# A change to a kernel

A Trainium2 kernel in raw Bass. Each change is traced through the code before it is run; then its result is given, and at the end why.

## The inputs

The reference program's inputs, by name, type and shape:

~~~text
L0_attn_x: float32 [8, 256, 128]
L0_attn_Wq: float32 [128, 128]
L0_attn_Wk: float32 [128, 128]
L0_attn_Wv: float32 [128, 128]
L0_ffn_Wg: float32 [128, 8]
L0_ffn_W1: float32 [8, 128, 512]
L0_ffn_b1: float32 [8, 512]
L0_ffn_W2: float32 [8, 512, 128]
L0_ffn_b2: float32 [8, 128]
L0_c: float32 [8, 128]
L0_wmod: float32 [128, 768]
L1_attn_W_qkv: float32 [384, 128]
L1_attn_b_qkv: float32 [384]
L1_attn_W_out: float32 [128, 128]
L1_attn_b_out: float32 [128]
L1_ffn_Wr: float32 [128, 8]
L1_ffn_br: float32 [8]
L1_ffn_W1: float32 [8, 128, 512]
L1_ffn_b1: float32 [8, 512]
L1_ffn_W2: float32 [8, 512, 128]
L1_ffn_b2: float32 [8, 128]
L1_c: float32 [8, 128]
L1_wmod: float32 [128, 768]
~~~

## The kernel

This version passes the check below. Parts that the changes do not touch are left out, as marked.

~~~python
import math
from contextlib import ExitStack
import concourse.bass as bass
from concourse import mybir
ALU = mybir.AluOpType
ACT = mybir.ActivationFunctionType
AX_X = mybir.AxisListType.X
F32 = mybir.dt.float32
BF16 = mybir.dt.bfloat16
I32 = mybir.dt.int32
P = 128
B = 8
T = 256
D = 128
N = B * T
NT = N // P
TB = T // P
E = 8
FF = 512
FC = FF // P
HEADS = 16
HD = D // HEADS
HP = HEADS // 2
BL = 64
NB = T // BL
VW = 2 * HD + 1
TOPK = 2
CAP = (N * 2 // E, math.ceil(1.2 * N / E))
NJ = [-(-c // P) for c in CAP]
ROWS = N + 4 * P
BITS = 30
ATT_SCALE = float(D) ** -0.5
LOC_SCALE = float(HD) ** -0.5
EPS = 1e-5
NEG = -1e30
LOOK = 3
def adaln_moe_kernel(nc, a, out):
    with ExitStack() as ctx:
        def sb(name, shape, dt=F32):
            return ctx.enter_context(nc.sbuf_tensor(name, shape, dt))
        def sem(name):
            return ctx.enter_context(nc.semaphore(name))
        bank = [ctx.enter_context(nc.psum_tensor(f"bank{i}", [P, 512], F32)) for i in range(8)]
        h_dram = [nc.dram_tensor(f"h_rows{l}", [ROWS, D], F32).ap() for l in range(2)]
        y_dram = [nc.dram_tensor(f"y_rows{l}", [ROWS, D], F32).ap() for l in range(2)]
        mod_dram = [nc.dram_tensor(f"mod_rows{l}", [B, 4 * D], F32).ap() for l in range(2)]
        ident = sb("ident", [P, P])
# ... lines 48 to 50 left out
        same = sb("same", [P, P], BF16)
        before = sb("before", [P, P], BF16)
        causal = sb("causal", [P, 3 * P])
        iota_row = sb("iota_row", [P, P], BF16)
        tile_no = sb("tile_no", [P, E, NT], BF16)
        part_no = sb("part_no", [P, 1])
        spare = sb("spare", [P, 4])
        nspare = sb("nspare", [P, 4])
        minus_half = sb("minus_half", [P, TB])
        head_mask = sb("head_mask", [P, HEADS])
        zeros = sb("zeros", [P, 4, D])
        vec_rows = sb("vec_rows", [P, P])
        vec_cols = sb("vec_cols", [P, P])
        B1C, BQC, CC = (0, E * FC), 2 * E * FC, (2 * E * FC + 3, 2 * E * FC + 3 + B)
        wmod = [sb(f"wmod{l}", [D, 6 * D]) for l in range(2)]
        w_att = sb("w_att", [D, 3, D])
        w_qkv = sb("w_qkv", [P, 3, D])
        w_qkvT = sb("w_qkvT", [D, 3, D])
        w_out = sb("w_out", [P, D])
        w_outT = sb("w_outT", [D, D])
        w_outT2 = sb("w_outT2", [D // 2, 2, D])
        b_out = sb("b_out", [P, D])
        bo_row = sb("bo_row", [P, D])
# ... lines 74 to 84 left out
        GA, SB_, CB, GB = range(4)
# ... lines 86 to 104 left out
        arena = sb("arena", [P, 2 * NB * HP * 2 * BL])
        q_mask = arena[:, :].rearrange("p (a n h k q) -> p a n h k q", a=2, n=NB, h=HP, k=2)
        hid = arena[:, 0:4096].rearrange("p (a c t) -> p a c t", a=2, c=FC)
        onehot = arena[:, 4096:6144].bitcast(BF16).rearrange("p (a i t) -> p a i t", a=2, i=NT)
        xg = arena[:, 6144:6144 + LOOK * 512].rearrange("p (a j d) -> p a j d", a=LOOK, j=4)
        v_grp = sb("v_grp", [P, 2, NB, 2, HP // 2, VW])
        o_blk = sb("o_blk", [P, 2, D // 2])
# ... lines 112 to 117 left out
        top8 = sb("top8", [P, NT, E])
        val = sb("val", [P, E, NT])
        valT = sb("valT", [P, P])
        junk = sb("junk", [P, P])
        cand = sb("cand", [P, 1], I32)
        cand_x = sb("cand_x", [P, 1], I32)
        step_i = sb("step_i", [P, BITS + 1], I32)
        step_f = sb("step_f", [P, BITS + 1])
        clear = sb("clear", [P, 1], I32)
        count = sb("count", [P, 1], BF16)
        cnt2 = sb("cnt2", [P, 2])
        cnt_b = sb("cnt_b", [P, 2, P], BF16)
        thr_b = sb("thr_b", [P, P])
        above = sb("above", [P, P], BF16)
        equal = sb("equal", [P, P], BF16)
        room = sb("room", [P, P])
        pos = sb("pos", [P, P])
        fits = sb("fits", [P, P])
        chosen = sb("chosen", [P, P])
        hi = sb("hi", [P, P])
        lo = sb("lo", [P, E, NT])
        gate_p = sb("gate_p", [P, 3, P], BF16)
        gate_r = sb("gate_r", [P, 2, P])
        slot_rhs = sb("slot_rhs", [P, P, 6, 4], BF16)
        slot = sb("slot", [P, 2, 6, 4])
        row_f = sb("row_f", [P, 2, 4])
        row_g = sb("row_g", [P, 2, 4])
# ... lines 145 to 151 left out
        s_wmod_in = sem("s_wmod_in")
        s_watt_in = sem("s_watt_in")
        s_wqkv_in = sem("s_wqkv_in")
        s_vec_in = sem("s_vec_in")
        s_bout_in = sem("s_bout_in")
# ... lines 157 to 166 left out
        s_scat = sem("s_scat")
        s_x_out = sem("s_x_out")
        s_zero_set = sem("s_zero_set")
        s_const_set = sem("s_const_set")
        s_vecT_done = sem("s_vecT_done")
        s_vecT_ready = sem("s_vecT_ready")
        s_ec_ready = sem("s_ec_ready")
# ... lines 174 to 178 left out
        s_wT_done = sem("s_wT_done")
        s_wT_ready = sem("s_wT_ready")
        s_bo_done = sem("s_bo_done")
        s_mv_ready = [sem(f"s_mv_ready{i}") for i in range(4)]
        s_rstd_ready = [sem(f"s_rstd_ready{i}") for i in range(4)]
        s_z_ready = sem("s_z_ready")
        s_tz_done = sem("s_tz_done")
# ... lines 186 to 193 left out
        s_qk_ready = sem("s_qk_ready")
        s_v_ready = sem("s_v_ready")
# ... lines 196 to 218 left out
        s_ex_in = sem("s_ex_in")
        s_ex_ready = sem("s_ex_ready")
        s_val_ready = sem("s_val_ready")
        s_valT_done = sem("s_valT_done")
        s_count_ready = sem("s_count_ready")
        s_total_done = sem("s_total_done")
        s_thr_ready = sem("s_thr_ready")
        s_thrT_done = sem("s_thrT_done")
        s_mask_ready = sem("s_mask_ready")
        s_prefix_done = sem("s_prefix_done")
        s_hot_ready = sem("s_hot_ready")
        s_slot_done = sem("s_slot_done")
# ... lines 231 to 243 left out
            def link(ins):
                n[0] += 1
                ins.then_inc(done, 1)
                eng.wait_ge(done, n[0])
# ... lines 248 to 256 left out
        def _(sp):
# ... lines 258 to 263 left out
                         a["L1_attn_b_qkv"].rearrange("(c p) -> c p", p=P)).then_inc(s_vec_in, 16)
            xs = a["L0_attn_x"].rearrange("b (t p) d -> p (b t) d", p=P)
            sp.dma_start(x[:, 0:4, :], xs[:, 0:4, :]).then_inc(s_x_in[0], 16)
            sp.dma_start(wmod[0][:], a["L0_wmod"]).then_inc(s_wmod_in, 16)
            for i, n in enumerate(("Wq", "Wk", "Wv")):
                sp.dma_start(w_att[:, i, :], a[f"L0_attn_{n}"]).then_inc(s_watt_in, 16)
            for q in range(1, 4):
                sp.dma_start(x[:, 4 * q:4 * q + 4, :], xs[:, 4 * q:4 * q + 4, :]).then_inc(s_x_in[q], 16)
            sp.dma_start(wmod[1][:], a["L1_wmod"]).then_inc(s_wmod_in, 16)
            sp.dma_start(w_gate[0][:], a["L0_ffn_Wg"]).then_inc(s_gate_in, 16)
            sp.dma_start(w_gate[1][:], a["L1_ffn_Wr"]).then_inc(s_gate_in, 16)
            sp.dma_start(b_gate[:], a["L1_ffn_br"].rearrange("(o e) -> o e", o=1).partition_broadcast(P)
# ... lines 276 to 318 left out
        def _(pool):
            link = chain(pool, s_pool_c)
            g = nc.gpsimd
            g.memset(zeros[:].rearrange("p a d -> p (a d)"), 0.0).then_inc(s_zero_set, 1)
            link(g.memset(ident[:], 0.0))
            link(g.affine_select(out=ident[:], in_=ident[:], compare_op=ALU.not_equal, fill=1.0, base=0,
                                 pattern=[[-1, P]], channel_multiplier=1))
            g.memset(ones[:], 1.0)
            g.memset(minus_half[:], -0.5)
            link(g.memset(ones_b[:], 1.0))
            g.iota(iota_row[:], [[1, P]], base=0, channel_multiplier=0, allow_small_or_imprecise_dtypes=True)
            g.iota(tile_no[:], [[0, E], [1, NT]], base=0, channel_multiplier=0, allow_small_or_imprecise_dtypes=True)
            g.iota(part_no[:], [[0, 1]], base=0, channel_multiplier=1, allow_small_or_imprecise_dtypes=True)
            g.iota(spare[:], [[P, 4]], base=N, channel_multiplier=1, allow_small_or_imprecise_dtypes=True)
            g.iota(nspare[:], [[-P, 4]], base=-N, channel_multiplier=-1, allow_small_or_imprecise_dtypes=True)
            for k in range(BITS):
                g.memset(step_f[:, k:k + 1], float(2 ** (BITS - 1 - k)))
            g.memset(step_f[:, BITS:BITS + 1], 0.0)
            link(g.memset(v_grp[:].rearrange("p a n h j c -> p (a n h j c)"), 0.0))
            for k in range(2):
                link(g.memset(v_grp[BL * k:BL * k + BL, :, :, k, :, 2 * HD:VW].rearrange("p a n j c -> p (a n) (j c)"),
# ... lines 340 to 355 left out
            link(g.affine_select(out=head_mask[:], in_=head_mask[:], compare_op=ALU.is_ge, fill=0.0, base=HD - 1,
                                 pattern=[[HD, HEADS]], channel_multiplier=-1))
            g.memset(ones[:, 0:1], 1.0).then_inc(s_const_set, 1)
            def pow_(u):
                n, b = u // B, u % B
                pool.wait_ge(s_mv_ready[n], b + 1)
                g.tensor_tensor(rstd[:, n, TB * b:TB * b + TB], var_eps[:, n, TB * b:TB * b + TB],
                                minus_half[:], ALU.pow).then_inc(s_rstd_ready[n], 1)
            def h2_(l, b):
                u = B * l + b
                pool.wait_ge(s_z2_ready, u + 1)
                if u >= 2:
                    pool.wait_ge(s_h2_out[b % 2], 16 * (u // 2))
                if u >= 2:
                    pool.wait_ge(s_t2_done, u - 1)
                pool.wait_ge(s_mod_in[l], 16)
                hb = h2[:, b % 2]
                cb = mod_b[l][:, b:b + 1, CB, :].to_broadcast([P, TB, D])
                sh = mod_b[l][:, b:b + 1, SB_, :].to_broadcast([P, TB, D])
                link(g.tensor_tensor(z2[:, b % 2], z2[:, b % 2], cb, ALU.mult))
                g.tensor_tensor(hb, z2[:, b % 2], sh, ALU.add).then_inc(s_h2_ready, 1)
# ... lines 377 to 386 left out
            def gather(l, e):
                if e == 0:
                    pool.wait_ge(s_h2_out[0], 16 * B // 2 * (l + 1))
                    pool.wait_ge(s_h2_out[1], 16 * B // 2 * (l + 1))
                    pool.wait_ge(s_zero_y, 16 * 2 * (1 + ROWS // (4 * P)))
                pool.wait_ge(s_idx_ready, E * l + e + 1)
                if E * l + e >= LOOK:
                    pool.wait_ge(s_tg_done, E * l + e + 1 - LOOK)
                for j in range(NJ[l]):
                    m = slot_rows(l, j)
                    g.indirect_dma_start(out=xg[0:m, e % LOOK, j, :], out_offset=None, in_=h_dram[l],
                                         in_offset=bass.IndirectOffsetOnAxis(ap=row_idx[0:m, e, j:j + 1], axis=0)
                                         ).then_inc(s_gath[e % LOOK], 16)
            def scatter(l, e):
                pool.wait_ge(s_o_ready, E * l + e + 1)
                if E * l + e >= 1:
                    pool.wait_ge(s_scat, 16 * scat_count(l, e))
                for j in range(NJ[l]):
                    m = slot_rows(l, j)
                    g.indirect_dma_start(out=y_dram[l],
                                         out_offset=bass.IndirectOffsetOnAxis(ap=row_idx[0:m, e, j:j + 1], axis=0),
                                         in_=o_e[0:m, e % 2, j, :], in_offset=None, compute_op=ALU.add
                                         ).then_inc(s_scat, 16)
            for st in range(B + 6):
                if 0 <= st - 5 < B:
                    h2_(0, st - 5)
                if 0 <= st - 4 < B:
                    pow_(B + st - 4)
                if 0 <= st < B:
                    pow_(st)
            for e in range(-LOOK, E):
                if e + LOOK < E:
                    gather(0, e + LOOK)
                if e >= 0:
                    scatter(0, e)
            for st in range(B + 6):
                if 0 <= st - 5 < B:
                    h2_(1, st - 5)
# ... lines 425 to 427 left out
                    qm_(st - 1)
                if 0 <= st - 4 < B:
                    pow_(3 * B + st - 4)
            for e in range(-LOOK, E):
                if e + LOOK < E:
                    gather(1, e + LOOK)
                if e >= 0:
                    scatter(1, e)
        @block.scalar
        def _(act):
            g = nc.scalar
            link = chain(act, s_act_c)
            act.wait_ge(s_vecT_ready, 1)
            g.activation(silu_t[:], vec_cols[:, CC[0]:CC[0] + 2 * B].rearrange("p (l b) -> p l b", l=2),
                         ACT.Exp, scale=-1.0).then_inc(s_ec_ready, 1)
# ... lines 443 to 478 left out
            def h2T_(u):
                act.wait_ge(s_t2_done, u + 1)
                if u >= 2:
                    act.wait_ge(s_lg_done, u - 1)
                g.copy(h2T[:, u % 2, :], bank[7][:, 0:T]).then_inc(s_h2T_ready, 1)
            def experts(l, fn):
                for e in range(-1, E):
                    u = E * l + e + 1
                    if e + 1 < E:
                        w = CAP[l]
                        act.wait_ge(s_tg_done, u + 1)
                        if u >= 2:
                            act.wait_ge(s_f1_done, FC * (u - 1))
                        g.copy(xgT[:, (e + 1) % 2, 0:w], bank[6][:, 0:w]).then_inc(s_xgT_ready, 1)
                        if u >= 2:
                            act.wait_ge(s_f2_done, u - 1)
                        for c in range(FC):
                            act.wait_ge(s_f1_done, FC * u + c + 1)
                            k = B1C[l] + FC * (e + 1) + c
                            g.activation(hid[:, (e + 1) % 2, c, 0:w], bank[c % 2][:, 0:w], fn,
                                         bias=vec_cols[:, k:k + 1]).then_inc(s_hid_ready, 1)
            for st in range(B + 6):
# ... lines 501 to 510 left out
                if 0 <= st - 5 < B:
                    h2T_(st - 5)
            act.wait_ge(s_lg_ready, B)
            g.activation(ex[:], lg[:], ACT.Exp, scale=-1.0).then_inc(s_ex_ready, 1)
            experts(0, ACT.Gelu)
            def vg_(b):
                act.wait_ge(s_lv_done, b + 1)
                if b >= 2:
                    act.wait_ge(s_lpv_done, NB * (b - 1))
                for k in range(2):
                    r = slice(BL * k, BL * k + BL)
# ... lines 522 to 559 left out
        def _(pe):
            g = nc.tensor
            def transposes(dst, srcs):
                c = 0
                for src in srcs:
                    m, k = src.shape[1], src.shape[0]
                    ins = g.transpose(dst[0:m, c:c + k], src, ident[0:k, 0:k])
                    c += k
                return ins
            pe.wait_ge(s_const_set, 1)
            pe.wait_ge(s_vec_in, 16 * 5)
            rows = CC[1] + B
            transposes(bank[0], [vec_rows[0:rows, :]]).then_inc(s_vecT_done, 1)
# ... lines 573 to 646 left out
            def search(l):
                pe.wait_ge(s_val_ready, l + 1)
                transposes(bank[0], [val[:].rearrange("p e i -> p (e i)")]).then_inc(s_valT_done, 1)
                for k in range(BITS):
                    pe.wait_ge(s_count_ready, BITS * l + k + 1)
                    g.matmul(bank[2][:, 0:1], same[:], count[:], start=True, stop=True).then_inc(s_total_done, 1)
                pe.wait_ge(s_thr_ready, l + 1)
                transposes(bank[3], [thr_b[:]]).then_inc(s_thrT_done, 1)
                pe.wait_ge(s_mask_ready, l + 1)
                pb = bank[0]
                for k, m in enumerate((above, equal)):
                    c = pb[:, k * P:(k + 1) * P]
                    g.matmul(c, upper[:], m[:], start=True, stop=False)
                    g.matmul(c, cnt_b[:, k, :], before[:], start=False, stop=True)
                g.matmul(pb[:, 2 * P:3 * P], cnt_b[:, 0, :], same[:], start=True, stop=True
                         ).then_inc(s_prefix_done, 1)
            def slots(l, e):
                u = E * l + e
                pe.wait_ge(s_hot_ready, u + 1)
                if u >= 2:
                    pe.wait_ge(s_slot_free, u - 1)
                for i in range(NT):
                    ins = g.matmul(bank[4 + e % 2][:, 0:24], onehot[:, e % 2, i, :],
                                   slot_rhs[:, e * NT + i].rearrange("p q j -> p (q j)"),
                                   start=(i == 0), stop=(i == NT - 1))
                ins.then_inc(s_slot_done, 1)
            def tg(l, e):
                u = E * l + e
                r = e % LOOK
                before_ = sum(NJ[ll] for ll in range(l + 1) for ee in range(E)
                              if ee % LOOK == r and (ll < l or ee <= e))
                pe.wait_ge(s_gath[r], 16 * before_)
                if u >= 1:
                    pe.wait_ge(s_xgT_ready, u)
                transposes(bank[6], [xg[0:slot_rows(l, j), r, j, :] for j in range(NJ[l])]).then_inc(s_tg_done, 1)
            def f1(l, e):
                u = E * l + e
                pe.wait_ge(s_w1_in[l], 16)
                pe.wait_ge(s_xgT_ready, u + 1)
                for c in range(FC):
                    if FC * u + c >= 2:
                        pe.wait_ge(s_hid_ready, FC * u + c - 1)
                    g.matmul(bank[c % 2][:, 0:CAP[l]], w1[l][:, e, c * P:(c + 1) * P], xgT[:, e % 2, 0:CAP[l]],
                             start=True, stop=True).then_inc(s_f1_done, 1)
            def f2(l, e):
                u = E * l + e
                pe.wait_ge(s_w2_in[l], 16)
                if u >= 2:
                    pe.wait_ge(s_o_ready, u - 1)
                pe.wait_ge(s_hid_ready, FC * (u + 1))
                for j in range(NJ[l]):
                    m = slot_rows(l, j)
                    for c in range(FC):
                        ins = g.matmul(bank[2 + e % 2][0:m, j * D:(j + 1) * D], hid[:, e % 2, c, j * P:j * P + m],
                                       w2[l][:, e, c, :], start=(c == 0), stop=(c == FC - 1))
                ins.then_inc(s_f2_done, 1)
            def experts(l):
                for e in range(-LOOK, E):
                    if 0 <= e + 1 < E:
                        tg(l, e + 1)
                        f1(l, e + 1)
                    if e + LOOK < E:
                        slots(l, e + LOOK)
                    if e >= 0:
                        f2(l, e)
            for st in range(B + 5):
                if 0 <= st - 5 < B:
                    t2(0, st - 5)
# ... lines 715 to 723 left out
                    tz(st)
                if 0 <= st - 2 < B:
                    tp(st - 2)
            pe.wait_ge(s_wqkv_in, 32)
            pe.wait_ge(s_qk_ready, B)
            pe.wait_ge(s_v_ready, B)
            transposes(bank[2], [w_qkv[:, i, :] for i in range(3)] + [w_out[:]]).then_inc(s_wT_done, 1)
            transposes(bank[3], [w_out[:, 0:D // 2], w_out[:, D // 2:D]]).then_inc(s_wT_done, 1)
            pe.wait_ge(s_wT_ready, 1)
            g.matmul(bank[1][:, 0:D], vec_cols[:, BQC + 2:BQC + 3].to_broadcast([P, P]), w_outT[:],
                     start=True, stop=True).then_inc(s_bo_done, 1)
            search(0)
            experts(0)
            def k_(b):
# ... lines 738 to 819 left out
        def _(dve):
# ... lines 821 to 913 left out
            def values_sigmoid():
                dve.wait_ge(s_ex_ready, 1)
                link(g.tensor_scalar(ex[:], ex[:], 1.0, None, ALU.add))
                link(g.reciprocal(val[:].rearrange("p e i -> p i e"), ex[:]))
# ... lines 918 to 943 left out
                link(g.scalar_tensor_tensor(out=val[:].rearrange("p e i -> p i e"), in0=tmp_a[:], scalar=-1.0,
                                            in1=ex[:], op0=ALU.add, op1=ALU.add))
            def search(l):
                g.memset(junk[:, 0:1], 0.0).then_inc(s_val_ready, 1)
                if l == 0:
                    link(g.tensor_copy(step_i[:], step_f[:]))
                link(g.tensor_copy(cand[:], step_i[:, 0:1]))
                dve.wait_ge(s_valT_done, l + 1)
                link(g.tensor_copy(valT[:], bank[0][:, 0:P]))
                thr = cand[:].bitcast(F32)
                for k in range(BITS):
                    g.tensor_scalar(junk[:], valT[:], thr, None, ALU.is_ge, ALU.add, accum_out=count[:]
                                    ).then_inc(s_count_ready, 1)
                    link(g.tensor_tensor(cand_x[:], cand[:], step_i[:, k + 1:k + 2], ALU.bitwise_xor))
                    dve.wait_ge(s_total_done, BITS * l + k + 1)
                    link(g.tensor_scalar(clear[:], bank[2][:, 0:1], float(CAP[l]), step_f[:, k:k + 1],
                                         ALU.is_lt, ALU.mult))
                    link(g.tensor_tensor(cand[:], cand_x[:], clear[:], ALU.bitwise_xor))
                g.tensor_scalar(thr_b[:], ones[:], thr, None, ALU.mult).then_inc(s_thr_ready, 1)
                link(g.tensor_scalar(junk[:], valT[:], thr, None, ALU.is_gt, ALU.add, accum_out=cnt2[:, 0:1]))
                link(g.tensor_scalar(junk[:], valT[:], thr, None, ALU.is_equal, ALU.add, accum_out=cnt2[:, 1:2]))
                for k in range(2):
                    g.tensor_scalar(cnt_b[:, k, :], ones_b[:], cnt2[:, k:k + 1], None, ALU.mult)
                v2 = val[:].rearrange("p e i -> p (e i)")
                link(g.tensor_copy(gate_p[:, 0, :], v2))
                link(g.tensor_tensor(gate_r[:, 0, :], v2, gate_p[:, 0, :], ALU.subtract))
                link(g.tensor_copy(gate_p[:, 1, :], gate_r[:, 0, :]))
                link(g.tensor_tensor(gate_r[:, 1, :], gate_r[:, 0, :], gate_p[:, 1, :], ALU.subtract))
                link(g.tensor_copy(gate_p[:, 2, :], gate_r[:, 1, :]))
                dve.wait_ge(s_thrT_done, l + 1)
                g.tensor_tensor(above[:], v2, bank[3][:, 0:P], ALU.is_gt)
                g.tensor_tensor(equal[:], v2, bank[3][:, 0:P], ALU.is_equal).then_inc(s_mask_ready, 1)
                dve.wait_ge(s_prefix_done, l + 1)
                n_above, n_equal = bank[0][:, 0:P], bank[0][:, P:2 * P]
                link(g.tensor_scalar(room[:], bank[0][:, 2 * P:3 * P], -1.0, float(CAP[l]), ALU.mult, ALU.add))
                link(g.tensor_tensor(pos[:], n_equal, room[:], ALU.min))
                link(g.tensor_tensor(fits[:], n_equal, room[:], ALU.is_lt))
                link(g.tensor_tensor(pos[:], n_above, pos[:], ALU.add))
                link(g.tensor_tensor(chosen[:], equal[:], fits[:], ALU.mult))
                link(g.tensor_tensor(chosen[:], chosen[:], above[:], ALU.add))
                link(g.tensor_scalar(hi[:], pos[:], float(P), None, ALU.is_ge))
                for k in (2, 3):
                    link(g.scalar_tensor_tensor(out=hi[:], in0=pos[:], scalar=float(k * P), in1=hi[:],
                                                op0=ALU.is_ge, op1=ALU.add))
                link(g.scalar_tensor_tensor(out=lo[:].rearrange("p e i -> p (e i)"), in0=hi[:], scalar=-float(P),
                                            in1=pos[:], op0=ALU.mult, op1=ALU.add))
                for j in range(4):
                    ins = g.scalar_tensor_tensor(out=slot_rhs[:, :, 0, j], in0=hi[:], scalar=float(j), in1=chosen[:],
                                                 op0=ALU.is_equal, op1=ALU.mult)
                link(ins)
                g.tensor_scalar(slot_rhs[:, :, 1, :], slot_rhs[:, :, 0, :], part_no[:, 0:1], None, ALU.mult)
                cols = [tile_no[:].rearrange("p e i -> p (e i)")] + [gate_p[:, k, :] for k in range(3)]
                for k, c in enumerate(cols):
                    ins = g.tensor_tensor(slot_rhs[:, :, 2 + k, :], slot_rhs[:, :, 0, :],
                                          c.unsqueeze(2).to_broadcast([P, P, 4]), ALU.mult)
                link(ins)
            def onehots(l, e):
                u = E * l + e
                if u >= 2:
                    dve.wait_ge(s_slot_done, u - 1)
                for i in range(NT):
                    ins = g.tensor_scalar(onehot[:, e % 2, i, :], iota_row[:], lo[:, e, i:i + 1], None, ALU.is_equal)
                ins.then_inc(s_hot_ready, 1)
            def slot_info(l, e):
                u = E * l + e
                k = e % 2
                dve.wait_ge(s_slot_done, u + 1)
                if l == 1:
                    dve.wait_ge(s_scat, 16 * scat_count(l, 0))
# ... lines 1013 to 1040 left out
                                          ALU.mult)
                ins.then_inc(s_o_ready, 1)
            def experts(l):
                for e in range(-LOOK, E):
                    if e + LOOK < E:
                        onehots(l, e + LOOK)
                        slot_info(l, e + LOOK)
                    if e >= 0:
                        expert_out(l, e)
            for st in range(B + 6):
                if st == 1:
                    modulation()
# ... lines 1053 to 1063 left out
                    lg_(0, st - 5)
                if 0 <= st - 3 < B:
                    layer_stats(B + st - 3)
            dve.wait_ge(s_wT_done, 2)
            g.tensor_copy(w_qkvT[:].rearrange("p k d -> p (k d)"), bank[2][:, 0:3 * D])
            g.tensor_copy(w_outT2[:].rearrange("p k d -> p (k d)"), bank[3][0:D // 2, 0:2 * D])
            g.tensor_copy(w_outT[:], bank[2][:, 3 * D:4 * D]).then_inc(s_wT_ready, 1)
            dve.wait_ge(s_bo_done, 1)
            dve.wait_ge(s_bout_in, 16)
            g.tensor_tensor(bo_row[:], bank[1][:, 0:D], b_out[:], ALU.add)
            values_sigmoid()
            search(0)
            experts(0)
            def lqk_(b):
                dve.wait_ge(s_qkv_done, B + b + 1)
                if b >= 2:
                    dve.wait_ge(s_ls_done, NB * (b - 1))
# ... lines 1081 to 1143 left out
_OUT = ((B, T, D), "float32")
def kernel(**inputs):
# ... lines 1146 to 1151 left out
    for name, value in inputs.items():
        arr = _np.ascontiguousarray(value)
        arrays[f"in_{name}"] = arr
        aps[name] = nc.dram_tensor(f"in_{name}", arr.shape, _mybir.dt.from_np(arr.dtype), kind="ExternalInput").ap()
    out = nc.dram_tensor("out_x", _OUT[0], _mybir.dt.from_np(_np.dtype(_OUT[1])), kind="ExternalOutput").ap()
# ... lines 1157 to 1160 left out
~~~

## The check

Each version is built for the chip and then run in the instruction-level simulator with its race detector on. The run must end, and the outputs must be finite and agree with the reference within bounds. A version can fail by a data race, a semaphore race, a deadlock, NaN or inf, wrong values, a read of memory that it has not written, or a refusal by the build. The simulator fills memory that was never written with NaN and refuses most reads of bytes that still belong to an earlier tile.

## Change 1, to the kernel above

~~~diff
--- before.py
+++ after.py
@@ -28,7 +28,8 @@
 CAP = (N * 2 // E, math.ceil(1.2 * N / E))
 NJ = [-(-c // P) for c in CAP]
 ROWS = N + 4 * P
-BITS = 30
+ROUNDS = 15
+TRY = 3
 ATT_SCALE = float(D) ** -0.5
 LOC_SCALE = float(HD) ** -0.5
 EPS = 1e-5
@@ -51,9 +52,8 @@
         same = sb("same", [P, P], BF16)
         before = sb("before", [P, P], BF16)
         causal = sb("causal", [P, 3 * P])
-        iota_row = sb("iota_row", [P, P], BF16)
-        tile_no = sb("tile_no", [P, E, NT], BF16)
-        part_no = sb("part_no", [P, 1])
+        iota_t = sb("iota_t", [P, P, NT], BF16)
+        hi_no = sb("hi_no", [P, 4])
         spare = sb("spare", [P, 4])
         nspare = sb("nspare", [P, 4])
         minus_half = sb("minus_half", [P, TB])
@@ -62,7 +62,8 @@
         vec_rows = sb("vec_rows", [P, P])
         vec_cols = sb("vec_cols", [P, P])
         B1C, BQC, CC = (0, E * FC), 2 * E * FC, (2 * E * FC + 3, 2 * E * FC + 3 + B)
-        wmod = [sb(f"wmod{l}", [D, 6 * D]) for l in range(2)]
+        wmod_2 = sb("wmod_2", [D, 2, 6 * D])
+        wmod = [wmod_2[:, l, :] for l in range(2)]
         w_att = sb("w_att", [D, 3, D])
         w_qkv = sb("w_qkv", [P, 3, D])
         w_qkvT = sb("w_qkvT", [D, 3, D])
@@ -105,7 +106,7 @@
         arena = sb("arena", [P, 2 * NB * HP * 2 * BL])
         q_mask = arena[:, :].rearrange("p (a n h k q) -> p a n h k q", a=2, n=NB, h=HP, k=2)
         hid = arena[:, 0:4096].rearrange("p (a c t) -> p a c t", a=2, c=FC)
-        onehot = arena[:, 4096:6144].bitcast(BF16).rearrange("p (a i t) -> p a i t", a=2, i=NT)
+        onehot = arena[:, 4096:6144].bitcast(BF16).rearrange("p (a t i) -> p a t i", a=2, i=NT)
         xg = arena[:, 6144:6144 + LOOK * 512].rearrange("p (a j d) -> p a j d", a=LOOK, j=4)
         v_grp = sb("v_grp", [P, 2, NB, 2, HP // 2, VW])
         o_blk = sb("o_blk", [P, 2, D // 2])
@@ -119,12 +120,14 @@
         val = sb("val", [P, E, NT])
         valT = sb("valT", [P, P])
         junk = sb("junk", [P, P])
-        cand = sb("cand", [P, 1], I32)
-        cand_x = sb("cand_x", [P, 1], I32)
-        step_i = sb("step_i", [P, BITS + 1], I32)
-        step_f = sb("step_f", [P, BITS + 1])
+        cand = sb("cand", [P, TRY], I32)
+        cand_x = sb("cand_x", [P, TRY], I32)
+        step_i = sb("step_i", [P, ROUNDS + 1, TRY], I32)
+        step_f = sb("step_f", [P, ROUNDS + 1, TRY])
+        cap_t = sb("cap_t", [P, 2, TRY])
+        fails = sb("fails", [P, TRY])
         clear = sb("clear", [P, 1], I32)
-        count = sb("count", [P, 1], BF16)
+        count = sb("count", [P, TRY], BF16)
         cnt2 = sb("cnt2", [P, 2])
         cnt_b = sb("cnt_b", [P, 2, P], BF16)
         thr_b = sb("thr_b", [P, P])
@@ -134,11 +137,11 @@
         pos = sb("pos", [P, P])
         fits = sb("fits", [P, P])
         chosen = sb("chosen", [P, P])
-        hi = sb("hi", [P, P])
-        lo = sb("lo", [P, E, NT])
-        gate_p = sb("gate_p", [P, 3, P], BF16)
+        hi = sb("hi", [P, E, NT])
+        lo = sb("lo", [P, E, NT], BF16)
+        aux = sb("aux", [P, P, 5], BF16)
         gate_r = sb("gate_r", [P, 2, P])
-        slot_rhs = sb("slot_rhs", [P, P, 6, 4], BF16)
+        slot_rhs = wmod_2[:].rearrange("p l k -> p (l k)").bitcast(BF16).rearrange("p (t q j) -> p t q j", q=6, j=4)
         slot = sb("slot", [P, 2, 6, 4])
         row_f = sb("row_f", [P, 2, 4])
         row_g = sb("row_g", [P, 2, 4])
@@ -167,6 +170,7 @@
         s_scat = sem("s_scat")
         s_x_out = sem("s_x_out")
         s_zero_set = sem("s_zero_set")
+        s_ident_set = sem("s_ident_set")
         s_const_set = sem("s_const_set")
         s_vecT_done = sem("s_vecT_done")
         s_vecT_ready = sem("s_vecT_ready")
@@ -179,6 +183,7 @@
         s_wT_done = sem("s_wT_done")
         s_wT_ready = sem("s_wT_ready")
         s_bo_done = sem("s_bo_done")
+        s_bo_ready = sem("s_bo_ready")
         s_mv_ready = [sem(f"s_mv_ready{i}") for i in range(4)]
         s_rstd_ready = [sem(f"s_rstd_ready{i}") for i in range(4)]
         s_z_ready = sem("s_z_ready")
@@ -219,6 +224,8 @@
         s_ex_in = sem("s_ex_in")
         s_ex_ready = sem("s_ex_ready")
         s_val_ready = sem("s_val_ready")
+        s_step_set = sem("s_step_set")
+        s_gate_ready = sem("s_gate_ready")
         s_valT_done = sem("s_valT_done")
         s_count_ready = sem("s_count_ready")
         s_total_done = sem("s_total_done")
@@ -264,12 +271,12 @@
                          a["L1_attn_b_qkv"].rearrange("(c p) -> c p", p=P)).then_inc(s_vec_in, 16)
             xs = a["L0_attn_x"].rearrange("b (t p) d -> p (b t) d", p=P)
             sp.dma_start(x[:, 0:4, :], xs[:, 0:4, :]).then_inc(s_x_in[0], 16)
-            sp.dma_start(wmod[0][:], a["L0_wmod"]).then_inc(s_wmod_in, 16)
+            sp.dma_start(wmod[0], a["L0_wmod"]).then_inc(s_wmod_in, 16)
             for i, n in enumerate(("Wq", "Wk", "Wv")):
                 sp.dma_start(w_att[:, i, :], a[f"L0_attn_{n}"]).then_inc(s_watt_in, 16)
             for q in range(1, 4):
                 sp.dma_start(x[:, 4 * q:4 * q + 4, :], xs[:, 4 * q:4 * q + 4, :]).then_inc(s_x_in[q], 16)
-            sp.dma_start(wmod[1][:], a["L1_wmod"]).then_inc(s_wmod_in, 16)
+            sp.dma_start(wmod[1], a["L1_wmod"]).then_inc(s_wmod_in, 16)
             sp.dma_start(w_gate[0][:], a["L0_ffn_Wg"]).then_inc(s_gate_in, 16)
             sp.dma_start(w_gate[1][:], a["L1_ffn_Wr"]).then_inc(s_gate_in, 16)
             sp.dma_start(b_gate[:], a["L1_ffn_br"].rearrange("(o e) -> o e", o=1).partition_broadcast(P)
@@ -319,21 +326,20 @@
         def _(pool):
             link = chain(pool, s_pool_c)
             g = nc.gpsimd
+            link(g.memset(ident[:], 0.0))
+            g.affine_select(out=ident[:], in_=ident[:], compare_op=ALU.not_equal, fill=1.0, base=0,
+                            pattern=[[-1, P]], channel_multiplier=1).then_inc(s_ident_set, 1)
+            link(g.memset(minus_half[:], -0.5))
             g.memset(zeros[:].rearrange("p a d -> p (a d)"), 0.0).then_inc(s_zero_set, 1)
-            link(g.memset(ident[:], 0.0))
-            link(g.affine_select(out=ident[:], in_=ident[:], compare_op=ALU.not_equal, fill=1.0, base=0,
-                                 pattern=[[-1, P]], channel_multiplier=1))
             g.memset(ones[:], 1.0)
-            g.memset(minus_half[:], -0.5)
             link(g.memset(ones_b[:], 1.0))
-            g.iota(iota_row[:], [[1, P]], base=0, channel_multiplier=0, allow_small_or_imprecise_dtypes=True)
-            g.iota(tile_no[:], [[0, E], [1, NT]], base=0, channel_multiplier=0, allow_small_or_imprecise_dtypes=True)
-            g.iota(part_no[:], [[0, 1]], base=0, channel_multiplier=1, allow_small_or_imprecise_dtypes=True)
+            g.iota(iota_t[:], [[1, P], [0, NT]], base=0, channel_multiplier=0, allow_small_or_imprecise_dtypes=True)
+            g.iota(hi_no[:], [[1, 4]], base=-64, channel_multiplier=0, allow_small_or_imprecise_dtypes=True)
+            g.iota(aux[:, :, 0], [[0, P]], base=0, channel_multiplier=1, allow_small_or_imprecise_dtypes=True)
+            g.iota(aux[:, :, 1].rearrange("p (e i) -> p e i", e=E), [[0, E], [1, NT]], base=0, channel_multiplier=0,
+                   allow_small_or_imprecise_dtypes=True)
             g.iota(spare[:], [[P, 4]], base=N, channel_multiplier=1, allow_small_or_imprecise_dtypes=True)
             g.iota(nspare[:], [[-P, 4]], base=-N, channel_multiplier=-1, allow_small_or_imprecise_dtypes=True)
-            for k in range(BITS):
-                g.memset(step_f[:, k:k + 1], float(2 ** (BITS - 1 - k)))
-            g.memset(step_f[:, BITS:BITS + 1], 0.0)
             link(g.memset(v_grp[:].rearrange("p a n h j c -> p (a n h j c)"), 0.0))
             for k in range(2):
                 link(g.memset(v_grp[BL * k:BL * k + BL, :, :, k, :, 2 * HD:VW].rearrange("p a n j c -> p (a n) (j c)"),
@@ -356,6 +362,23 @@
             link(g.affine_select(out=head_mask[:], in_=head_mask[:], compare_op=ALU.is_ge, fill=0.0, base=HD - 1,
                                  pattern=[[HD, HEADS]], channel_multiplier=-1))
             g.memset(ones[:, 0:1], 1.0).then_inc(s_const_set, 1)
+            def steps():
+                for r in range(ROUNDS):
+                    for k in range(TRY):
+                        g.memset(step_f[:, r, k:k + 1], float((TRY - k) * 4 ** (ROUNDS - 1 - r)))
+                for l in range(2):
+                    g.memset(cap_t[:, l, :], float(CAP[l]))
+                g.memset(step_f[:, ROUNDS, :], 0.0).then_inc(s_step_set, 1)
+            def gate_parts(l):
+                pool.wait_ge(s_val_ready, l + 1)
+                if l == 1:
+                    pool.wait_ge(s_slot_done, E)
+                v2 = val[:].rearrange("p e i -> p (e i)")
+                link(g.tensor_copy(aux[:, :, 2], v2))
+                link(g.tensor_tensor(gate_r[:, 0, :], v2, aux[:, :, 2], ALU.subtract))
+                link(g.tensor_copy(aux[:, :, 3], gate_r[:, 0, :]))
+                link(g.tensor_tensor(gate_r[:, 1, :], gate_r[:, 0, :], aux[:, :, 3], ALU.subtract))
+                g.tensor_copy(aux[:, :, 4], gate_r[:, 1, :]).then_inc(s_gate_ready, 1)
             def pow_(u):
                 n, b = u // B, u % B
                 pool.wait_ge(s_mv_ready[n], b + 1)
@@ -408,17 +431,20 @@
                                          in_=o_e[0:m, e % 2, j, :], in_offset=None, compute_op=ALU.add
                                          ).then_inc(s_scat, 16)
             for st in range(B + 6):
+                if st == 4:
+                    steps()
                 if 0 <= st - 5 < B:
                     h2_(0, st - 5)
                 if 0 <= st - 4 < B:
                     pow_(B + st - 4)
                 if 0 <= st < B:
                     pow_(st)
-            for e in range(-LOOK, E):
-                if e + LOOK < E:
-                    gather(0, e + LOOK)
-                if e >= 0:
-                    scatter(0, e)
+            gate_parts(0)
+            for st in range(E + 5):
+                if 0 <= st - 5 < E:
+                    scatter(0, st - 5)
+                if 0 <= st < E:
+                    gather(0, st)
             for st in range(B + 6):
                 if 0 <= st - 5 < B:
                     h2_(1, st - 5)
@@ -428,11 +454,12 @@
                     qm_(st - 1)
                 if 0 <= st - 4 < B:
                     pow_(3 * B + st - 4)
-            for e in range(-LOOK, E):
-                if e + LOOK < E:
-                    gather(1, e + LOOK)
-                if e >= 0:
-                    scatter(1, e)
+            gate_parts(1)
+            for st in range(E + 5):
+                if 0 <= st - 5 < E:
+                    scatter(1, st - 5)
+                if 0 <= st < E:
+                    gather(1, st)
         @block.scalar
         def _(act):
             g = nc.scalar
@@ -512,6 +539,12 @@
                     h2T_(st - 5)
             act.wait_ge(s_lg_ready, B)
             g.activation(ex[:], lg[:], ACT.Exp, scale=-1.0).then_inc(s_ex_ready, 1)
+            act.wait_ge(s_wT_done, 2)
+            g.copy(w_outT[:], bank[3][:, 2 * D:3 * D]).then_inc(s_wT_ready, 1)
+            g.copy(w_outT2[:].rearrange("p k d -> p (k d)"), bank[3][0:D // 2, 0:2 * D])
+            g.copy(w_qkvT[:].rearrange("p k d -> p (k d)"), bank[2][:, 0:3 * D]).then_inc(s_wT_ready, 1)
+            act.wait_ge(s_bo_done, 1)
+            g.copy(bo_row[:], bank[1][:, 0:D]).then_inc(s_bo_ready, 1)
             experts(0, ACT.Gelu)
             def vg_(b):
                 act.wait_ge(s_lv_done, b + 1)
@@ -566,7 +599,7 @@
                     ins = g.transpose(dst[0:m, c:c + k], src, ident[0:k, 0:k])
                     c += k
                 return ins
-            pe.wait_ge(s_const_set, 1)
+            pe.wait_ge(s_ident_set, 1)
             pe.wait_ge(s_vec_in, 16 * 5)
             rows = CC[1] + B
             transposes(bank[0], [vec_rows[0:rows, :]]).then_inc(s_vecT_done, 1)
@@ -647,9 +680,9 @@
             def search(l):
                 pe.wait_ge(s_val_ready, l + 1)
                 transposes(bank[0], [val[:].rearrange("p e i -> p (e i)")]).then_inc(s_valT_done, 1)
-                for k in range(BITS):
-                    pe.wait_ge(s_count_ready, BITS * l + k + 1)
-                    g.matmul(bank[2][:, 0:1], same[:], count[:], start=True, stop=True).then_inc(s_total_done, 1)
+                for r in range(ROUNDS):
+                    pe.wait_ge(s_count_ready, ROUNDS * l + r + 1)
+                    g.matmul(bank[2][:, 0:TRY], same[:], count[:], start=True, stop=True).then_inc(s_total_done, 1)
                 pe.wait_ge(s_thr_ready, l + 1)
                 transposes(bank[3], [thr_b[:]]).then_inc(s_thrT_done, 1)
                 pe.wait_ge(s_mask_ready, l + 1)
@@ -660,13 +693,15 @@
                     g.matmul(c, cnt_b[:, k, :], before[:], start=False, stop=True)
                 g.matmul(pb[:, 2 * P:3 * P], cnt_b[:, 0, :], same[:], start=True, stop=True
                          ).then_inc(s_prefix_done, 1)
+                if l == 0:
+                    turn_weights()
             def slots(l, e):
                 u = E * l + e
                 pe.wait_ge(s_hot_ready, u + 1)
                 if u >= 2:
                     pe.wait_ge(s_slot_free, u - 1)
                 for i in range(NT):
-                    ins = g.matmul(bank[4 + e % 2][:, 0:24], onehot[:, e % 2, i, :],
+                    ins = g.matmul(bank[4 + e % 2][:, 0:24], onehot[:, e % 2, :, i],
                                    slot_rhs[:, e * NT + i].rearrange("p q j -> p (q j)"),
                                    start=(i == 0), stop=(i == NT - 1))
                 ins.then_inc(s_slot_done, 1)
@@ -701,14 +736,15 @@
                                        w2[l][:, e, c, :], start=(c == 0), stop=(c == FC - 1))
                 ins.then_inc(s_f2_done, 1)
             def experts(l):
-                for e in range(-LOOK, E):
-                    if 0 <= e + 1 < E:
-                        tg(l, e + 1)
-                        f1(l, e + 1)
-                    if e + LOOK < E:
-                        slots(l, e + LOOK)
-                    if e >= 0:
-                        f2(l, e)
+                for st in range(E + 3):
+                    if 0 <= st < E:
+                        slots(l, st)
+                    if 0 <= st - 2 < E:
+                        tg(l, st - 2)
+                    if 0 <= st - 3 < E:
+                        f2(l, st - 3)
+                    if 0 <= st - 2 < E:
+                        f1(l, st - 2)
             for st in range(B + 5):
                 if 0 <= st - 5 < B:
                     t2(0, st - 5)
@@ -724,14 +760,15 @@
                     tz(st)
                 if 0 <= st - 2 < B:
                     tp(st - 2)
-            pe.wait_ge(s_wqkv_in, 32)
-            pe.wait_ge(s_qk_ready, B)
-            pe.wait_ge(s_v_ready, B)
-            transposes(bank[2], [w_qkv[:, i, :] for i in range(3)] + [w_out[:]]).then_inc(s_wT_done, 1)
-            transposes(bank[3], [w_out[:, 0:D // 2], w_out[:, D // 2:D]]).then_inc(s_wT_done, 1)
-            pe.wait_ge(s_wT_ready, 1)
-            g.matmul(bank[1][:, 0:D], vec_cols[:, BQC + 2:BQC + 3].to_broadcast([P, P]), w_outT[:],
-                     start=True, stop=True).then_inc(s_bo_done, 1)
+            def turn_weights():
+                pe.wait_ge(s_wqkv_in, 32)
+                transposes(bank[2], [w_qkv[:, i, :] for i in range(3)]).then_inc(s_wT_done, 1)
+                transposes(bank[3], [w_out[:, 0:D // 2], w_out[:, D // 2:D], w_out[:]]).then_inc(s_wT_done, 1)
+                pe.wait_ge(s_wT_ready, 1)
+                g.matmul(bank[1][:, 0:D], vec_cols[:, BQC + 2:BQC + 3].to_broadcast([P, P]), w_outT[:],
+                         start=True, stop=True).then_inc(s_bo_done, 1)
+                pe.wait_ge(s_wT_ready, 2)
+                pe.wait_ge(s_bo_ready, 1)
             search(0)
             experts(0)
             def k_(b):
@@ -946,64 +983,66 @@
             def search(l):
                 g.memset(junk[:, 0:1], 0.0).then_inc(s_val_ready, 1)
                 if l == 0:
-                    link(g.tensor_copy(step_i[:], step_f[:]))
-                link(g.tensor_copy(cand[:], step_i[:, 0:1]))
+                    dve.wait_ge(s_step_set, 1)
+                    link(g.tensor_copy(step_i[:].rearrange("p r k -> p (r k)"), step_f[:].rearrange("p r k -> p (r k)")))
+                link(g.tensor_copy(cand[:], step_i[:, 0, :]))
                 dve.wait_ge(s_valT_done, l + 1)
                 link(g.tensor_copy(valT[:], bank[0][:, 0:P]))
-                thr = cand[:].bitcast(F32)
-                for k in range(BITS):
-                    g.tensor_scalar(junk[:], valT[:], thr, None, ALU.is_ge, ALU.add, accum_out=count[:]
-                                    ).then_inc(s_count_ready, 1)
-                    link(g.tensor_tensor(cand_x[:], cand[:], step_i[:, k + 1:k + 2], ALU.bitwise_xor))
-                    dve.wait_ge(s_total_done, BITS * l + k + 1)
-                    link(g.tensor_scalar(clear[:], bank[2][:, 0:1], float(CAP[l]), step_f[:, k:k + 1],
-                                         ALU.is_lt, ALU.mult))
-                    link(g.tensor_tensor(cand[:], cand_x[:], clear[:], ALU.bitwise_xor))
+                thr = cand[:, 0:1].bitcast(F32)
+                for r in range(ROUNDS):
+                    for k in range(TRY):
+                        ins = g.tensor_scalar(junk[:], valT[:], cand[:, k:k + 1].bitcast(F32), None, ALU.is_ge, ALU.add,
+                                              accum_out=count[:, k:k + 1])
+                    ins.then_inc(s_count_ready, 1)
+                    link(g.tensor_tensor(cand_x[:], cand[:, 0:1].to_broadcast([P, TRY]), step_i[:, r + 1, :],
+                                         ALU.bitwise_xor))
+                    dve.wait_ge(s_total_done, ROUNDS * l + r + 1)
+                    with nc.allow_low_precision(reason="at most two bits, exact as an integer"):
+                        link(g.tensor_tensor_reduce(out=fails[:], in0=bank[2][:, 0:TRY], in1=cap_t[:, l, :],
+                                                    scale=float(4 ** (ROUNDS - 1 - r)), scalar=0.0, op0=ALU.is_lt,
+                                                    op1=ALU.add, accum_out=clear[:]))
+                    link(g.tensor_tensor(cand[:], cand_x[:], clear[:].to_broadcast([P, TRY]), ALU.bitwise_xor))
                 g.tensor_scalar(thr_b[:], ones[:], thr, None, ALU.mult).then_inc(s_thr_ready, 1)
-                link(g.tensor_scalar(junk[:], valT[:], thr, None, ALU.is_gt, ALU.add, accum_out=cnt2[:, 0:1]))
+                g.tensor_scalar(junk[:], valT[:], thr, None, ALU.is_gt, ALU.add, accum_out=cnt2[:, 0:1])
                 link(g.tensor_scalar(junk[:], valT[:], thr, None, ALU.is_equal, ALU.add, accum_out=cnt2[:, 1:2]))
                 for k in range(2):
                     g.tensor_scalar(cnt_b[:, k, :], ones_b[:], cnt2[:, k:k + 1], None, ALU.mult)
                 v2 = val[:].rearrange("p e i -> p (e i)")
-                link(g.tensor_copy(gate_p[:, 0, :], v2))
-                link(g.tensor_tensor(gate_r[:, 0, :], v2, gate_p[:, 0, :], ALU.subtract))
-                link(g.tensor_copy(gate_p[:, 1, :], gate_r[:, 0, :]))
-                link(g.tensor_tensor(gate_r[:, 1, :], gate_r[:, 0, :], gate_p[:, 1, :], ALU.subtract))
-                link(g.tensor_copy(gate_p[:, 2, :], gate_r[:, 1, :]))
                 dve.wait_ge(s_thrT_done, l + 1)
                 g.tensor_tensor(above[:], v2, bank[3][:, 0:P], ALU.is_gt)
                 g.tensor_tensor(equal[:], v2, bank[3][:, 0:P], ALU.is_equal).then_inc(s_mask_ready, 1)
+                dve.wait_ge(s_mask_ready, l + 1)
                 dve.wait_ge(s_prefix_done, l + 1)
                 n_above, n_equal = bank[0][:, 0:P], bank[0][:, P:2 * P]
                 link(g.tensor_scalar(room[:], bank[0][:, 2 * P:3 * P], -1.0, float(CAP[l]), ALU.mult, ALU.add))
-                link(g.tensor_tensor(pos[:], n_equal, room[:], ALU.min))
+                g.tensor_tensor(pos[:], n_equal, room[:], ALU.min)
                 link(g.tensor_tensor(fits[:], n_equal, room[:], ALU.is_lt))
-                link(g.tensor_tensor(pos[:], n_above, pos[:], ALU.add))
+                g.tensor_tensor(pos[:], n_above, pos[:], ALU.add)
                 link(g.tensor_tensor(chosen[:], equal[:], fits[:], ALU.mult))
+                h2d = hi[:].rearrange("p e i -> p (e i)")
+                g.tensor_scalar(h2d, pos[:], float(P), None, ALU.is_ge)
                 link(g.tensor_tensor(chosen[:], chosen[:], above[:], ALU.add))
-                link(g.tensor_scalar(hi[:], pos[:], float(P), None, ALU.is_ge))
-                for k in (2, 3):
-                    link(g.scalar_tensor_tensor(out=hi[:], in0=pos[:], scalar=float(k * P), in1=hi[:],
+                for k in range(2, NJ[l]):
+                    link(g.scalar_tensor_tensor(out=h2d, in0=pos[:], scalar=float(k * P), in1=h2d,
                                                 op0=ALU.is_ge, op1=ALU.add))
-                link(g.scalar_tensor_tensor(out=lo[:].rearrange("p e i -> p (e i)"), in0=hi[:], scalar=-float(P),
-                                            in1=pos[:], op0=ALU.mult, op1=ALU.add))
-                for j in range(4):
-                    ins = g.scalar_tensor_tensor(out=slot_rhs[:, :, 0, j], in0=hi[:], scalar=float(j), in1=chosen[:],
-                                                 op0=ALU.is_equal, op1=ALU.mult)
-                link(ins)
-                g.tensor_scalar(slot_rhs[:, :, 1, :], slot_rhs[:, :, 0, :], part_no[:, 0:1], None, ALU.mult)
-                cols = [tile_no[:].rearrange("p e i -> p (e i)")] + [gate_p[:, k, :] for k in range(3)]
-                for k, c in enumerate(cols):
-                    ins = g.tensor_tensor(slot_rhs[:, :, 2 + k, :], slot_rhs[:, :, 0, :],
-                                          c.unsqueeze(2).to_broadcast([P, P, 4]), ALU.mult)
-                link(ins)
+                g.scalar_tensor_tensor(out=lo[:].rearrange("p e i -> p (e i)"), in0=h2d, scalar=-float(P),
+                                       in1=pos[:], op0=ALU.mult, op1=ALU.add)
+                link(g.scalar_tensor_tensor(out=h2d, in0=chosen[:], scalar=-64.0, in1=h2d, op0=ALU.mult, op1=ALU.add))
+            def slot_columns(l, e):
+                c = slice(e * NT, (e + 1) * NT)
+                if l == 1:
+                    dve.wait_ge(s_slot_done, E)
+                dve.wait_ge(s_gate_ready, l + 1)
+                link(g.tensor_tensor(slot_rhs[:, c, 0, :], hi[:, e, :].unsqueeze(2).to_broadcast([P, NT, 4]),
+                                     hi_no[:].unsqueeze(1).to_broadcast([P, NT, 4]), ALU.is_equal))
+                link(g.tensor_tensor(slot_rhs[:, c, 1:6, :], slot_rhs[:, c, 0:1, :].to_broadcast([P, NT, 5, 4]),
+                                     aux[:, c, :].unsqueeze(3).to_broadcast([P, NT, 5, 4]), ALU.mult))
             def onehots(l, e):
                 u = E * l + e
                 if u >= 2:
                     dve.wait_ge(s_slot_done, u - 1)
-                for i in range(NT):
-                    ins = g.tensor_scalar(onehot[:, e % 2, i, :], iota_row[:], lo[:, e, i:i + 1], None, ALU.is_equal)
-                ins.then_inc(s_hot_ready, 1)
+                g.tensor_tensor(onehot[:, e % 2], iota_t[:], lo[:, e, :].unsqueeze(1).to_broadcast([P, P, NT]),
+                                ALU.is_equal).then_inc(s_hot_ready, 1)
             def slot_info(l, e):
                 u = E * l + e
                 k = e % 2
@@ -1041,12 +1080,17 @@
                                           ALU.mult)
                 ins.then_inc(s_o_ready, 1)
             def experts(l):
-                for e in range(-LOOK, E):
-                    if e + LOOK < E:
-                        onehots(l, e + LOOK)
-                        slot_info(l, e + LOOK)
-                    if e >= 0:
-                        expert_out(l, e)
+                for st in range(E + 5):
+                    if st == 0:
+                        slot_columns(l, 0)
+                    if 0 <= st < E:
+                        onehots(l, st)
+                    if 0 <= st - 5 < E:
+                        expert_out(l, st - 5)
+                    if 0 <= st + 1 < E:
+                        slot_columns(l, st + 1)
+                    if 0 <= st < E:
+                        slot_info(l, st)
             for st in range(B + 6):
                 if st == 1:
                     modulation()
@@ -1064,16 +1108,12 @@
                     lg_(0, st - 5)
                 if 0 <= st - 3 < B:
                     layer_stats(B + st - 3)
-            dve.wait_ge(s_wT_done, 2)
-            g.tensor_copy(w_qkvT[:].rearrange("p k d -> p (k d)"), bank[2][:, 0:3 * D])
-            g.tensor_copy(w_outT2[:].rearrange("p k d -> p (k d)"), bank[3][0:D // 2, 0:2 * D])
-            g.tensor_copy(w_outT[:], bank[2][:, 3 * D:4 * D]).then_inc(s_wT_ready, 1)
-            dve.wait_ge(s_bo_done, 1)
-            dve.wait_ge(s_bout_in, 16)
-            g.tensor_tensor(bo_row[:], bank[1][:, 0:D], b_out[:], ALU.add)
             values_sigmoid()
             search(0)
             experts(0)
+            dve.wait_ge(s_bo_ready, 1)
+            dve.wait_ge(s_bout_in, 16)
+            g.tensor_tensor(bo_row[:], bo_row[:], b_out[:], ALU.add)
             def lqk_(b):
                 dve.wait_ge(s_qkv_done, B + b + 1)
                 if b >= 2:
~~~

### Trace

1. Diff order.
- Constants: BITS=30 becomes ROUNDS=15 and TRY=3. iota_t, hi_no, aux, cap_t and fails arrive. iota_row, tile_no, part_no and gate_p go. lo becomes BF16.
- wmod becomes views of wmod_2, and slot_rhs a BF16 view of the same bytes. onehot becomes (a t i).
- Semaphores s_ident_set, s_bo_ready, s_step_set, s_gate_ready.
- Pool: ident built first; steps(); gate_parts; scatter(st-5) then gather(st).
- ACT: evacuates banks 1, 2, 3 for the turned weights.
- PE: waits s_ident_set; three-column search matmul; turn_weights after search(0); new expert order.
- DVE: radix-4 search, fewer links, slot_columns, broadcast one-hots, new expert order, bo_row added after experts(0).

2. Does the radix-4 search reach the same threshold? step_f[r,k] = (3-k)*4^(14-r). At r=0 the tries are 3, 2, 1 times 2^28. clear = fails*4^(14-r). With two fails the digit is 3 xor 2 = 1, which is 3-2, so the xor removes the right amount for 0 to 3 fails. At r=7 the scale is 4^7 and the next steps are multiples of 4^6, disjoint bits. At r=14, step_i[:,15,:] is 0, so all three cand columns hold the result and `thr = cand[:, 0:1]` is it. Fifteen digits cover the old 30 bits, and every step is exact in fp32. Values agree.

3. Is the round ordered? The third count instruction increments s_count_ready, and VectorE is strict FIFO, so the first two columns are done. PE waits ROUNDS*l+r+1: 1, 8, 15, then 16 to 30 for l=1. DVE waits s_total_done at the same values before reading `bank[2][:, 0:TRY]`, and the linked reduce ends before the next count, so PE rewrites bank 2 after that read. Counts are at most 128 per partition, exact in bf16. The adjacent junk writes are on one in-order engine and junk is never read.

4. Is the tensor_tensor_reduce legal? One input is PSUM, the other is SBUF cap_t, within the one-PSUM-input rule. `accum_out=clear[:]` is I32, while the Trainium skill (scalar operands and state page) states that the accumulator-read instruction fails a compile-time type check on int32 tensors. The earlier accumulators were BF16 and F32, so this is new. The line stands inside `nc.allow_low_precision(...)`, which addresses a precision check for exactly this output; whether tensor_tensor_reduce writes through that same accumulator-read instruction is not shown. This remains an open risk of refusal.

5. Dropped links. `pos` (min) is unlinked, but the linked `fits` follows, so its completion covers pos. The second pos is covered by linked `chosen`; h2d by the linked chosen add. lo reads h2d before the linked last write of h2d, in order. above and equal are covered by the new `dve.wait_ge(s_mask_ready, l + 1)`. The first cnt2 column is covered by the second's link. All reads come after a wait.

6. Ranking values. NJ is 4 for CAP 512 and 3 for 308, so l=1 uses thresholds 128 and 256, enough for pos below 308. Chosen entries give hi-64 in -64..-61, matched by hi_no's base -64; unchosen stay at 0 or above and give zero. lo of a chosen token is 0..127, exact in bf16. An unchosen lo may match a one-hot, but its slot_rhs is zero.

7. Does the slot_rhs alias fit and come late enough? 2*768 fp32 = 3072 bf16-pairs' worth of 6144 bytes, and 128*6*4 bf16 is also 6144 bytes. The first write is in experts(0). modulation() is called once, at st 1, and takes no layer; its body and the PE matmuls are left out, but silu_t holds both layers (`l=2`). The DVE passes that stage before slot_columns. For l=1, `wait_ge(s_slot_done, E)` holds rewriting until the layer 0 matmuls end. The printed lines show no later wmod read.

8. Shapes. slot_columns' second instruction spans [P,16,5,4]: three free dims, as the s3s3d3 layout of tensor_tensor allows. It reads q=0 and writes q=1..5, after the linked write of q=0. aux columns are part, tile and three gate parts, the old q order. onehot is 2*128*16 bf16 = 8192 bytes, equal to 2048 fp32; matmul takes `[:, e % 2, :, i]`, 128 columns, matching iota_t's t.

9. New producers. Pool iotas precede s_gate_ready on the Pool FIFO; slot_columns(l,0) waits it before the first onehots, covering iota_t and hi_no. step_f and cap_t precede s_step_set. gate_parts waits s_val_ready; the Pool copies and subtracts are linked. For l=1 it waits s_slot_done 8; slot_columns(0,7) precedes onehots(0,7), which that matmul needed, so aux is free. val is not rewritten for l=1 before DVE saw s_gate_ready 1.

10. PE now waits only s_ident_set. ident's memset is linked before affine_select, which increments. The other Pool constants used in search come before pow_ on Pool, and search waits s_val_ready, downstream of s_rstd_ready. Constants read in the left-out PE lines are not shown.

11. Removed waits s_qk_ready and s_v_ready. Banks 0, 2 and 3 are next written in search(0), after s_val_ready. That follows all earlier DVE work and, through s_ex_ready, all earlier ACT work; Pool and DMA cannot read PSUM. Bank 1 is written after that too.

12. turn_weights. PE reaches it after s_mask_ready and the prefix matmuls, so DVE is done with banks 2 and 3. Third transpose lands at columns 256:384, which ACT copies as 2D:3D. ACT's wT_ready values are 1 then 2, w_outT2 between them in FIFO. PE waits 1, then 2 and s_bo_ready 1, so f1 and f2 reuse banks 1 to 3 only afterwards. The search needs nothing ACT does after s_ex_ready, so no cycle forms. DVE adds b_out after s_bo_ready.

13. Expert cycle? st=2: slots(2) needs slot_free 1, from slot_info(0) at DVE st 0; tg(0) needs gather(0); f1(0) needs xgT 1. st=5: onehots(5) waits slot_done 4 and precedes expert_out(0), so slots(5) passes; f2(2) waits o_ready 1, from expert_out(0), needing f2_done 1 from PE st 3. gather(5) follows scatter(0) and needs tg_done 3, from PE st 4. ACT u=2 waits f1_done 4 and f2_done 1, both from st 3. PE st 10 ends with f2(7), hid_ready 32; DVE st 12 ends with expert_out(7). No cycle.

14. slot_info now leads expert_out by up to four experts. row_idx is indexed by e; the gate buffer's depth is in left-out lines (slot_info, expert_out), so nothing is charged there.

15. Weighing: no race, hang or wrong value follows from the printed lines. The riskiest new access is slot_rhs over wmod, closed by the single early modulation() call and the s_slot_done waits. The residual doubt is the int32 accumulator of step 4, wrapped in an explicit allowance. The forecast is a pass.

Verdict before the run: it passes the check (chance of passing: 70 in 100).

### Result

The version was refused by the build.

~~~text
AssertionError: tensor_tensor_reduce: (op0=is_lt, op1=add) has no custom-DVE op; supported combos are [('add', 'add'), ('add', 'max'), ('add', 'min'), ('mult', 'add'), ('mult', 'max'), ('subtract', 'max')]
  line 1197, in kernel: adaln_moe_kernel(nc, aps, out)
  line 856, in adaln_moe_kernel: @block.vector
  line 1112, in _: search(0)
  line 1001, in search: link(g.tensor_tensor_reduce(out=fails[:], in0=bank[2][:, 0:TRY], in1=cap_t[:, l, :],
~~~

## Trying a fix

The message refuses `tensor_tensor_reduce` for its operator pair: `op0=ALU.is_lt, op1=ALU.add` is not among the six supported pairs, where `add` as reduction goes only with `add` or `mult`. Step 4 feared the int32 `accum_out`, which the message does not name. The change's reduce in `search` sets it off; no other printed line uses that instruction. A repair must count, per partition, the tries whose total is below `CAP[l]`, and supply that count times `4 ** (ROUNDS - 1 - r)` as int32. The bound is the same for all three, so no second tensor is needed: `tensor_scalar` with `None, ALU.is_lt, ALU.add` and an accumulator has the form of the existing count lines. An F32 `fail_n` holds the count, and a second `tensor_scalar` scales it into `clear`. `cap_t` is then unused.

~~~diff
--- before.py
+++ after.py
@@ -125,5 +125,5 @@
         step_i = sb("step_i", [P, ROUNDS + 1, TRY], I32)
         step_f = sb("step_f", [P, ROUNDS + 1, TRY])
-        cap_t = sb("cap_t", [P, 2, TRY])
+        fail_n = sb("fail_n", [P, 1])
         fails = sb("fails", [P, TRY])
         clear = sb("clear", [P, 1], I32)
@@ -367,6 +367,4 @@
                     for k in range(TRY):
                         g.memset(step_f[:, r, k:k + 1], float((TRY - k) * 4 ** (ROUNDS - 1 - r)))
-                for l in range(2):
-                    g.memset(cap_t[:, l, :], float(CAP[l]))
                 g.memset(step_f[:, ROUNDS, :], 0.0).then_inc(s_step_set, 1)
             def gate_parts(l):
@@ -998,8 +996,7 @@
                                          ALU.bitwise_xor))
                     dve.wait_ge(s_total_done, ROUNDS * l + r + 1)
-                    with nc.allow_low_precision(reason="at most two bits, exact as an integer"):
-                        link(g.tensor_tensor_reduce(out=fails[:], in0=bank[2][:, 0:TRY], in1=cap_t[:, l, :],
-                                                    scale=float(4 ** (ROUNDS - 1 - r)), scalar=0.0, op0=ALU.is_lt,
-                                                    op1=ALU.add, accum_out=clear[:]))
+                    link(g.tensor_scalar(fails[:], bank[2][:, 0:TRY], float(CAP[l]), None, ALU.is_lt, ALU.add,
+                                         accum_out=fail_n[:]))
+                    link(g.tensor_scalar(clear[:], fail_n[:], float(4 ** (ROUNDS - 1 - r)), None, ALU.mult))
                     link(g.tensor_tensor(cand[:], cand_x[:], clear[:].to_broadcast([P, TRY]), ALU.bitwise_xor))
                 g.tensor_scalar(thr_b[:], ones[:], thr, None, ALU.mult).then_inc(s_thr_ready, 1)
~~~

Both new instructions use forms that the passing kernel already builds, and both are linked, so `fail_n` is complete before it is scaled and `clear` before the xor. The largest product, 3 times 2 to the 28th, is exact in F32 and fits int32. Bank 2 is still read before the next count. The remaining risk is a second fault hidden by the early refusal, above all in the broadcast shapes of `slot_columns` or the left-out lines. Chance of passing: 73 in 100.

The patched version failed with a data race.

~~~text
RaceCondition: Single-core race (core 0)
WRITE(junk) without proper synchronization with prior op WRITE(junk) which is DVE instruction #217, but this WRITE is only synchronized with DVE instructions through #216.
Prior Instruction I-4213 : DVE TensorScalarPtr wait:S[s_dve_c]>=74 out=[dt.float32@junk_set:[[128, 128], [1, 128]], dt.bfloat16@count_set:[[3, 128], [1, 1]]] in=[dt.float32@valT_set:[[128, 128], [1, 128]], dt.float32@cand_set:[[3, 128], [1, 1]]] op0=AluOpType.is_ge reverse0=False op1=AluOpType.add reverse1=False apply_transpose=False is_tensor_scalar_addr=False is_scalar_tensor_tensor=False is_tensor_tensor_scan=False negate_second_output=False 
[cut]
~~~

### A second try, on top of the first

The refusal is gone and the build completes; the race it hid now shows. The message names a write of `junk` ordered only through DVE instruction #216, against the prior write of `junk` in #217, an `is_ge` count with a `count` column; the rest is cut. The change put `TRY` counts in a row, each with `out` on `junk[:]` and no link between them, so step 3's in-order argument does not satisfy the detector. The `is_gt` count lost its link before the `is_equal` count in the same way. `lo` reads `h2d`, and the next instruction rewrites it unlinked. The repair must give each unlinked write its own bytes or a wait. `room` and `pos` are idle during the search, so they take the extra dumps without restoring links; `lo`, whose reader conflict is real, gets its link.

~~~diff
--- before.py
+++ after.py
@@ -990,6 +990,6 @@
                 for r in range(ROUNDS):
                     for k in range(TRY):
-                        ins = g.tensor_scalar(junk[:], valT[:], cand[:, k:k + 1].bitcast(F32), None, ALU.is_ge, ALU.add,
-                                              accum_out=count[:, k:k + 1])
+                        ins = g.tensor_scalar((junk, room, pos)[k][:], valT[:], cand[:, k:k + 1].bitcast(F32), None,
+                                              ALU.is_ge, ALU.add, accum_out=count[:, k:k + 1])
                     ins.then_inc(s_count_ready, 1)
                     link(g.tensor_tensor(cand_x[:], cand[:, 0:1].to_broadcast([P, TRY]), step_i[:, r + 1, :],
@@ -1001,5 +1001,5 @@
                     link(g.tensor_tensor(cand[:], cand_x[:], clear[:].to_broadcast([P, TRY]), ALU.bitwise_xor))
                 g.tensor_scalar(thr_b[:], ones[:], thr, None, ALU.mult).then_inc(s_thr_ready, 1)
-                g.tensor_scalar(junk[:], valT[:], thr, None, ALU.is_gt, ALU.add, accum_out=cnt2[:, 0:1])
+                g.tensor_scalar(room[:], valT[:], thr, None, ALU.is_gt, ALU.add, accum_out=cnt2[:, 0:1])
                 link(g.tensor_scalar(junk[:], valT[:], thr, None, ALU.is_equal, ALU.add, accum_out=cnt2[:, 1:2]))
                 for k in range(2):
@@ -1023,6 +1023,6 @@
                     link(g.scalar_tensor_tensor(out=h2d, in0=pos[:], scalar=float(k * P), in1=h2d,
                                                 op0=ALU.is_ge, op1=ALU.add))
-                g.scalar_tensor_tensor(out=lo[:].rearrange("p e i -> p (e i)"), in0=h2d, scalar=-float(P),
-                                       in1=pos[:], op0=ALU.mult, op1=ALU.add)
+                link(g.scalar_tensor_tensor(out=lo[:].rearrange("p e i -> p (e i)"), in0=h2d, scalar=-float(P),
+                                            in1=pos[:], op0=ALU.mult, op1=ALU.add))
                 link(g.scalar_tensor_tensor(out=h2d, in0=chosen[:], scalar=-64.0, in1=h2d, op0=ALU.mult, op1=ALU.add))
             def slot_columns(l, e):
~~~

Within a round the three dumps now lie in three tensors, and the linked `cand_x` xor follows them before the next round writes any again. The linked `is_equal` count covers the dump in `room` before `room` takes its real value. No space is added. Other unlinked pairs on `pos` and `h2d` have a linked instruction between them. What remains is a hidden fault in left-out lines, such as buffers of `slot_info` that now runs further ahead. Chance of passing: 70 in 100.

The patched version passed the check.

The run confirms that the refusal and the race are gone for this check; the patched version was not run on a chip. The separate dump tensors do not order the counts; they remove the overlap, so the counts need no wait between them, and the `is_gt` count stays without its former link. No printed line reads `junk`, so the patch removes an overlap that the detector flags rather than a wrong value seen in a run. The link on `lo` gives one back. The second try calls that "reader conflict" "real", but the link may be more order than needed. That try also says that the next instruction rewrites `h2d` "unlinked"; the rewrite already had its link, and it was `lo` that had none.

## Why change 1 failed

Two rules decide, each stated by a message. `tensor_tensor_reduce` exists only for listed op pairs, and the detector wants a wait or an explicit drain between two VectorE instructions that write the same bytes, even on one engine. Before the change, `tensor_scalar` computed `clear` with `ALU.is_lt, ALU.mult`, a linked `cand_x` xor followed each round's single dump, and the `is_gt` count had its own link.

On a chip. The build refuses this version, so no program exists and nothing reaches a chip.

The trace in hindsight. Step 4 looked at the right instruction but tested only its operands, not its op pair. It checked the PSUM input and the int32 `accum_out=clear[:]`, and left "an open risk of refusal". Whether the int32 accumulator alone would be refused was not run. The passing kernel's printed lines never use that builder, a sign that the pair had no precedent there.

Step 3 closed the unlinked `junk` writes by in-order issue and by `junk` never being read. The second run refutes that for the check. Step 5 made the same slip: it called the first `cnt2` column covered by the second's link, but did not look at the `junk` that both counts write. So step 15's "no race" fell as well.

Step 13 misplaces one count: `f1_done` 4 comes from `f1(0)`, which PE issues at st 2, and only `f2_done` 1 comes from st 3. The finding of no cycle is unchanged.

Step 7 also misnames a size: 2*768 fp32 values are 3072 bf16 values, or 1536 pairs, not 3072 pairs. The 6144 bytes and the fit hold.

To carry over. When a change brings in a fused builder such as `tensor_tensor_reduce`, check that its exact pair of `op0` and `op1` is supported, apart from the legality of its memories and dtypes. When a link is dropped, or instructions are added in a row without one, check every output of each unlinked instruction, an unread dump included, for the next write of the same bytes.
